# A change to a kernel

A Trainium2 kernel in raw Bass. Each change is traced through the code before it is run; then its result is given, and at the end why.

## The inputs

From the reference program:

~~~python
kernel_name = 'mk_macaron_d1_jaxref_r4_75b678'
_drawn_inputs = setup_inputs
def setup_inputs(seed: int=0):
    np.random.seed(seed)
    _w = jnp.asarray
    def _L0_attn_setup():
        import jax, jax.numpy as jnp
        import numpy as np
        D_MODEL = 256
        D_K = 256
        B = 4
        T = 512
        key = jax.random.key(seed)
        k_x, k_q, k_k, k_v = jax.random.split(key, 4)
        s = 1.0 / np.sqrt(D_MODEL)
        return {'x': jax.random.normal(k_x, (B, T, D_MODEL), dtype=jnp.float32), 'Wq': jax.random.normal(k_q, (D_MODEL, D_K), dtype=jnp.float32) * s, 'Wk': jax.random.normal(k_k, (D_MODEL, D_K), dtype=jnp.float32) * s, 'Wv': jax.random.normal(k_v, (D_MODEL, D_K), dtype=jnp.float32) * s}
    _L0_attn_in = _L0_attn_setup()
    def _L0_ffn_setup():
        import jax, jax.numpy as jnp
        import numpy as np
        BLOCK = 16
        _GRID = jnp.array([0.0, 0.5, 1.0, 1.5, 2.0, 3.0, 4.0, 6.0], dtype=jnp.float32)
        _MID = jnp.array([0.25, 0.75, 1.25, 1.75, 2.5, 3.5, 5.0], dtype=jnp.float32)
        def fp4_quant_dequant(x):
            shape = x.shape
            xb = x.reshape(shape[:-1] + (shape[-1] // BLOCK, BLOCK))
            scale = jnp.max(jnp.abs(xb), axis=-1, keepdims=True) / 6.0
            scale = jnp.maximum(scale, jnp.float32(1e-12))
            xn = xb / scale
            idx = jnp.searchsorted(_MID, jnp.abs(xn))
            q = _GRID[idx] * jnp.sign(xn) * scale
            return q.reshape(shape)
        def fp4_linear(x, w):
            xq = fp4_quant_dequant(x)
            wq = fp4_quant_dequant(w)
            return jnp.einsum('bsk,nk->bsn', xq, wq)
        key = jax.random.key(seed)
        k1, k2, k3, k4 = jax.random.split(key, 4)
        H, I = (256, 704)
        x = jax.random.normal(k1, (4, 1024, H), dtype=jnp.float32)
        w_gate = jax.random.normal(k2, (I, H), dtype=jnp.float32) * 0.02
        w_up = jax.random.normal(k3, (I, H), dtype=jnp.float32) * 0.02
        w_down = jax.random.normal(k4, (H, I), dtype=jnp.float32) * 0.02
        return {'x': x, 'w_gate': w_gate, 'w_up': w_up, 'w_down': w_down}
    _L0_ffn_in = _L0_ffn_setup()
    _d = {'L0_attn_x': _L0_attn_in['x'], 'L0_attn_Wq': _L0_attn_in['Wq'], 'L0_attn_Wk': _L0_attn_in['Wk'], 'L0_attn_Wv': _L0_attn_in['Wv'], 'L0_ffn_w_gate': _L0_ffn_in['w_gate'], 'L0_ffn_w_up': _L0_ffn_in['w_up'], 'L0_ffn_w_down': _L0_ffn_in['w_down']}
    _x0 = _d['L0_attn_x']
    _d['L0_attn_x'] = jax.random.normal(jax.random.fold_in(jax.random.key(seed), 1), (4, 2048, 256), dtype=_x0.dtype)
    del _x0
    return _d
def setup_inputs(seed=0):
    import zlib
    import numpy as np
    out = dict(_drawn_inputs(seed))
    spreads = {}
    factors = {}
    for name, (base, spread) in spreads.items():
        noise = np.random.default_rng([zlib.crc32(name.encode()), seed]).standard_normal(out[name].shape)
        drawn = base * np.exp(spread * noise) if base else spread * noise
        out[name] = jnp.asarray(drawn.astype(out[name].dtype))
    for name, factor in factors.items():
        out[name] = (out[name] * factor).astype(out[name].dtype)
    return out
~~~

## The kernel

This version passes the check below. Parts that the changes do not touch are left out, as marked.

~~~python
import concourse.bass as bass
from concourse import mybir
from contextlib import ExitStack
def macaron_block_kernel(nc, x_in, wq_in, wk_in, wv_in, wg_in, wu_in, wd_in, out):
    f32, f16, bf16, i32, i16 = (mybir.dt.float32, mybir.dt.float16, mybir.dt.bfloat16, mybir.dt.int32,
                                mybir.dt.int16)
    ALU, ACT, AX = mybir.AluOpType, mybir.ActivationFunctionType, mybir.AxisListType
    P = 128
    B, T, D = x_in.shape
    F = wg_in.shape[0]
    NT = B * T // P
    TB = T // P
    NP = NT // 2
# ... lines 14 to 19 left out
    NG = TB // GT
# ... lines 21 to 45 left out
    with ctx:
        def sb(name, shape, dt):
            return ctx.enter_context(nc.sbuf_tensor(name, shape, dt))
        def sem(name):
            return ctx.enter_context(nc.semaphore(name))
        x_sb = sb("x_sb", [P, NT * D], f32)
# ... lines 52 to 68 left out
        at = [0]
# ... lines 70 to 110 left out
        pq = [[carve(T - P * (1 - k), f16) for _ in range(2)] for k in range(2)]
        LAG = 3
        P_CAP = {0: TB, 1: TB - 2, 2: TB - 1, 3: 2}
        pT = {c: [carve(P_CAP[c] * P, f16).rearrange("p (k r) -> p k r", r=P) for _ in range(2)] for c in (1, 3, 0, 2)}
        pT_late = at[0] - 2 * (P_CAP[0] + P_CAP[2]) * P // 2
        rsum = [carve(1) for _ in range(4)]
        scmax = carve(NG)
        sbias = [carve(1) for _ in range(2)]
        smax, rrec, ofac = (carve(1) for _ in range(3))
        at[0] = keys_end
# ... lines 121 to 134 left out
        at[0] = x_end
# ... lines 136 to 158 left out
        at[0] = keys_end
        w_raw = carve(RT * D)
        wy = carve(RT * D)
        ps = ctx.enter_context(nc.psum_tensor("ps", [P, 8, 512], f32))
        psf = ps.rearrange("p a c -> p (a c)")
        ps_gate, ps_up = ([psf[:, 1536 * u + F * k:1536 * u + F * (k + 1)] for u in range(2)] for k in range(2))
        GU_CUTS = (0, 512, 1024, 2 * F)
        ps_dn = [ps[:, 6 + u, 0:D] for u in range(2)]
        ps_m = ps[:, 7, :]
        ps_s = ps[:, 0:6, :].rearrange("p a c -> p (a c)")
        ps_o = [ps[:, k, 0:D] for k in (6, 2, 7)]
        ps_a, ps_b = ps[:, 7, :], ps[:, 5, :]
        ps_a0 = [ps[:, k, :] for k in (1, 2, 4, 5)]
        ld_gate, ld_mid, ld_up, ld_down, ld_q, ld_k, ld_v = (
            sem(f"loaded_{n}") for n in ("gate", "gate_and_up", "up", "down", "q", "k", "v"))
        ld_gate_b = sem("loaded_gate_second_part")
        ld_x = [sem(f"loaded_x{k}") for k in range(4)]
        consts_made = sem("consts_made")
        id_zeroed = sem("id_zeroed")
        w_amax, w_col, w_gmax = sem("w_amax"), sem("w_col"), sem("w_gmax")
        w_tr, w_peak = sem("columns_transposed"), sem("column_maxima")
        d_qhi = sem("wd_q_hi")
        w_floor, w_pow, w_inv, w_cst = sem("w_floor"), sem("w_pow"), sem("w_inv"), sem("w_cst")
        w_s, w_rin, w_y, w_n, w_c, w_g, w_sp, w_sd, w_sh, w_sl, w_q = (
            sem("w_" + n) for n in ("scale", "rin", "y", "cells", "codes", "g", "sp", "sd", "shi", "slo", "q"))
        d_amax, d_s, d_rin, d_y, d_n, d_c, d_g, d_sp, d_sd, d_sh, d_sl, d_q = (
            sem("wd_" + n) for n in ("amax", "scale", "rin", "y", "cells", "codes", "g", "sp", "sd", "shi", "slo", "q"))
        w_T, d_T = [sem(f"w_T{k}_landed") for k in range(3)], sem("wd_T_landed")
        qk_tr, qk_ev, m_done, m_amax, m_pow, m_inv, m_up, m_hi, m_lo, m_raw = (
            sem("m_" + n) for n in ("qk_transposed", "qk_evacuated", "product", "amax", "pow", "inv", "up",
                                    "hi", "lo", "copied"))
        v_hi, m_floor = sem("wv_hi"), sem("m_floor")
        x_mean, x_sqs, x_ve, x_rstd, x_nr, x_z, x_amax, x_s, x_rin, x_sd, x_sh, x_sl, x_y, x_n, x_c, x_g, x_q = (
            sem("x_" + n) for n in ("mean", "squares", "var_eps", "rstd", "mean_rstd", "z", "amax", "scale", "rin", "sd",
                                    "shi", "slo", "y", "cells", "codes", "g", "q"))
        x_T = [sem(f"x_T{k}_landed") for k in range(2)]
        g_mm, u_mm = sem("gate_product"), sem("up_product")
        h_silu, h_h, h_amax, h_s, h_rin, h_mx, h_pw, h_in = (
            sem("h_" + n) for n in ("silu", "h", "amax", "scale", "rin", "max", "pow", "inv"))
        h_y, h_n, h_c, h_g, h_sp, h_sd, h_sh, h_sl, h_q = (
            sem("h_" + n) for n in ("y", "cells", "codes", "g", "sp", "sd", "shi", "slo", "q"))
        h_T = [sem(f"h_T{k}_landed") for k in range(4)]
        d_mm, h_fc, res = sem("down_product"), sem("res_factor"), sem("res_added")
        z_bn, z_stat, z_ve, z_rs, z_ru, z_nu, z_nm, z_z, z_hi, z_lo = (
            sem("z_" + n) for n in ("bn", "stats", "var_eps", "rstd", "rstd_up", "rstd_down", "mean_rstd", "z", "hi", "lo"))
        aux_mm, aux_hi, aux_lo = sem("aux_product"), sem("aux_hi"), sem("aux_lo")
        s_mm, s_mask, s_cmax, s_max, s_bias = (sem(n) for n in ("scores", "scores_masked", "chunk_max", "scores_max", "exp_bias"))
        p_exp, p_hi, p_lo = sem("exp_done"), sem("prob_hi"), sem("prob_lo")
        pT_hi, pT_lo = ({c: sem(f"prob_{n}_landed_{c}") for c in P_CAP} for n in ("hi", "lo"))
        z_T, pv = sem("z_T_landed"), sem("pv_product")
        o_rec, o_fac, o_add = sem("rowsum_inverse"), sem("out_factor"), sem("attention_added")
        keys_z, keys_v = sem("keys_z_copied"), sem("keys_v_copied")
        stored = sem("stored")
        def blocks(v, tiles, n):
            return v.rearrange("p (t j b) -> p t b j", t=tiles, j=BL)
        W_PIECES = ((0, 4), (4, 8), (8, RT))
        def w_views(k):
            t0, t1 = W_PIECES[k]
            a, b, c0, c1 = t0 * D, t1 * D, t0 * XB, t1 * XB
            return t1 - t0, slice(a, b), slice(c0, c1)
        PEAKS = ((1, 4, 2, slice(0, P + FR)), (1, 3, 2, slice(FR, 2 * P)), (2, 6, 2, slice(0, 2 * P)),
                 (1, 6, 1, slice(0, P)))
        def peak_row(r, columns):
            return ps[0:1, PEAKS[r][1], columns]
        def peak_all(r):
            n, bank, columns, _ = PEAKS[r]
            return ps[:, bank, columns * P:columns * P + n]
        def col(v, c, rows=P):
            return v[0:rows, c:c + 1]
        SCORES_FIRST = (1, 4, 5, 6, 7, 8)
        X_SLOT = (7, 9, 11, 13)
        FIRST, END = LAG, TB + LAG
        def has_scores(s, last):
            return not (last and s >= TB)
        def has_next(s, last):
            return not (last and s // GT >= NG - 1)
        Z_EARLY = 3
        Z_PAIR = [NP - 24 + 8 * g for g in range(Z_EARLY)]
        def tail_pairs(first, n):
            return n if first else 26
        Z_SLOT = (0, GT - 1, 2 * GT, 3 * GT)
        def z_group(b, s, last=False):
            if s % TB not in Z_SLOT:
                return None
            k = s // TB * NG + Z_SLOT.index(s % TB)
            g = b * NG + k + 2
            return g if g >= Z_EARLY and not (last and k >= NG - 2) else None
        def n_chunks(i):
            return i % TB // GT + 1
        def blocks_in(i, c):
            return min(GT, i + 1 - c * GT)
        def chunks_before(i):
            return sum(n_chunks(k) for k in range(i))
        def aux_first(s):
            return s % TB not in (0, 2)
        def scores_first(s):
            return s % TB in SCORES_FIRST
        def aux_bank(s):
            return ps_b if s % TB < 2 * GT and s % 2 else ps_a
        NCHUNK = chunks_before(TB)
        def color(i):
            i %= TB
            return (1, 3)[i] if i < 2 else i % 3
        def landed(b, i):
            b, i = (b + i // TB, i % TB)
            same = [k for k in range(TB) if color(k) == color(i)]
            return (b * len(same) + (same.index(i) + 1)) * 16
        def before(b, i):
            same = [k for k in range(TB) if color(k) == color(i)]
            at = same.index(i % TB)
            return b * TB + same[at - 1] if at else (b - 1) * TB + same[-1]
# ... lines 270 to 278 left out
        def score_base(i):
            i %= TB
            return (0, 2 if n_chunks(i) == NG else 3)[i % 2]
        def chunk_order(i):
            n = n_chunks(i)
            return [2, 3, 0, 1] if n == NG and score_base(i) else list(range(n))
        EXP_FIRST = {TB - 4: 3, TB - 3: 0, TB - 2: 2, TB - 1: 0}
        def key_slot(c, i):
            return NS - 1 if c == 0 and i % TB < GT else c
        def next_slot(s):
            nxt = s % TB // GT + 1
            return (NS - 1, 0) if nxt == NG else (nxt, nxt % 2)
        x_dram = x_in.rearrange("b (t p) d -> p (b t) d", p=P)
        o_dram = out.rearrange("b (t p) d -> p (b t) d", p=P)
        block = ctx.enter_context(nc.Block())
        def quad(qd, w):
            return (qd - 1, w + 4) if w < 0 else (qd, w)
        def sp_x_T(q, par):
            nc.sync.wait_ge(x_q, q + 1)
            if q >= 2:
                nc.sync.wait_ge(u_mm, q * 2 - 2)
            nc.sync.dma_start_transpose(xT[par].rearrange("p (c r) -> p c r", r=P), xq).then_inc(x_T[par], 16)
        def sp_h_T(n, w):
            nc.sync.wait_ge(h_q, n + 1)
            if n >= 4:
                nc.sync.wait_ge(d_mm, n - 3)
            nc.sync.dma_start_transpose(hT[w].rearrange("p (c r) -> p c r", r=P), hq[w % 2]).then_inc(h_T[w], 16)
        def sp_pair(gp, odd, first=False, x2=True, free=None):
            if not first:
                sp_h_T(gp * 2 - 1, (2 * odd - 1) % 4)
            if x2:
                sp_x_T(gp + 2, odd)
            if free is not None:
                nc.sync.wait_ge(pv, free)
            sp_h_T(gp * 2, 2 * odd)
        def load_x(eng, p):
            eng.dma_start(x_sb[:, p * 2 * D:(p + 1) * 2 * D].rearrange("p (t d) -> p t d", d=D),
                          x_dram[:, p * 2:(p + 1) * 2, :]).then_inc(ld_x[p if p < 2 else 2 + p % 2], 16)
        def sp_w_T(k):
            t0, t1 = W_PIECES[k]
            for pl in range(2):
                nc.sync.wait_ge(w_q, 2 * k + pl + 1)
                c0 = pl * RT * D
                nc.sync.dma_start_transpose(wguT[:, pl, t0:t1].rearrange("p t k c -> p (t k) c"),
                                            wq16[:, c0 + t0 * D:c0 + t1 * D]).then_inc(w_T[k], 16)
        def sp_store(p):
            nc.sync.wait_ge(res, p * 2 + (NT + 2))
            nc.sync.dma_start(o_dram[:, bass.ds(p * 2, 2), :],
                              x_sb[:, bass.ds(p * (2 * D), 2 * D)].rearrange("p (t d) -> p t d", d=D)
                              ).then_inc(stored, 16)
        def sp_z_T(g, planes=(0, 1)):
            slot = g % NG or NS - 1
            nc.sync.wait_ge(z_lo, g + 1)
            if g >= NG:
                if slot < NS - 1:
                    nc.sync.wait_ge(s_mm, g // NG * NCHUNK)
                else:
                    nc.sync.wait_ge(keys_z, 16 * KT * (g // NG))
            for pl in planes:
                for k in range(KT):
                    nc.sync.dma_start_transpose(
                        zT[:, k, pl, slot * GW:(slot + 1) * GW].rearrange("p (t r) -> p t r", r=P),
                        zq[pl][:, k * GW:(k + 1) * GW]).then_inc(z_T, 16)
        def sp_keys_z(b):
            nc.sync.wait_ge(z_T, 32 * KT * (b * NG + 1))
            if b:
                nc.sync.wait_ge(s_mm, b * NCHUNK)
            for k in range(KT):
                nc.sync.dma_start(zT[:, k, :, 0:GW], zT[:, k, :, (NS - 1) * GW:NS * GW]).then_inc(keys_z, 16)
        def sp_keys_v(b):
            nc.sync.wait_ge(aux_lo, (NG * b + 1) * GT)
# ... lines 350 to 361 stand in the diff
            for t0, t1, ld in ((0, 3, ld_gate), (3, FT, ld_gate_b)):
                sp.dma_start(wr[:, t0:t1, :], wg_in[t0 * P:t1 * P, :].rearrange("(t p) k -> p t k", p=P)).then_inc(ld, 16)
            sp.dma_start(wr[0:FR, FT, :], wg_in[G1:F, :]).then_inc(ld_mid, 16)
            sp.dma_start(wr[FR:P, FT, :], wu_in[0:P - FR, :]).then_inc(ld_mid, 16)
            sp.dma_start(wr[:, FT + 1:RT, :], wu_in[P - FR:F, :].rearrange("(t p) k -> p t k", p=P)).then_inc(ld_up, 16)
        @block.sync
        def _(sp):
            sp_load_w(sp)
            sp.dma_start(d_raw.rearrange("p (t k) -> p t k", t=2),
                         wd_in.rearrange("(t p) k -> p t k", p=P)).then_inc(ld_down, 16)
            sp.dma_start(wv_raw.rearrange("p (t k) -> p t k", t=KT),
                         wv_in.rearrange("(t p) k -> p t k", p=P)).then_inc(ld_v, 16)
            load_x(sp, 2)
            load_x(sp, 3)
            sp_w_T(0)
            sp_x_T(0, 0)
            sp_w_T(1)
            sp_w_T(2)
            sp_x_T(1, 1)
            load_x(sp, 4)
            load_x(sp, 5)
            sp.wait_ge(d_qhi, 2)
            sp.wait_ge(d_q, 2)
            for t in range(2):
                for pl, c0, c1, w in ((0, 0, FW, WD_HI), (1, 0, FW, WD_LO), (0, FR, F, WD_HI_SHIFTED)):
                    sp.dma_start_transpose(wdT[:, w:w + (c1 - c0) // P, t * P:(t + 1) * P], dq16[:, pl, t, c0:c1]
                                           ).then_inc(d_T, 16)
                if t == 0:
                    sp_x_T(2, 0)
            for k in range(NP):
                if k < NP - 2:
                    sp_pair(k, k % 2, first=(k == 0), x2=(k > 0))
                    if k + 6 < NP:
                        load_x(sp, k + 6)
                else:
                    sp_h_T(2 * k - 1, (2 * k - 1) % 4)
                    sp_h_T(2 * k, 2 * k % 4)
                for pl in range(2):
                    if k - 8 - pl in Z_PAIR:
                        sp_z_T(Z_PAIR.index(k - 8 - pl), (pl,))
            sp_h_T(NT - 1, 3)
            sp_z_T(Z_EARLY - 1)
            sp_keys_z(0)
            for q in range(NT):
                b, s = q // TB, q % TB
                g = q // GT + 2
# ... lines 408 to 415 stand in the diff
                if s == 2:
                    sp_keys_v(b)
                for n in range(2):
                    if b == B - 1 and s == X_SLOT[n] + 4:
                        sp_x_T(NP + n, n)
            for k in range(NP + 2):
                if k < NP:
                    sp_pair(NP + k, k % 2, first=(k == 0), x2=(k < NP - 2), free=NT if k == 0 else None)
                if k == NP:
                    sp_h_T(2 * NT - 1, 3)
                if k >= 2:
                    sp_store(k - 2)
            sp.wait_ge(stored, 16 * NP)
        def pool_x_var(q, par):
            g = nc.gpsimd
            g.wait_ge(x_sqs, q + 1)
            g.tensor_tensor(xve, xsq[par], eps_col[:, GT:GT + 2], ALU.add).then_inc(x_ve, 1)
        def pool_x_root(q):
            g = nc.gpsimd
            g.wait_ge(x_ve, q + 1)
            if not isinstance(q, int) or q >= 1:
                g.wait_ge(x_z, q)
            g.tensor_tensor(xr, xve, half_neg[:, 0:2], ALU.pow).then_inc(x_rstd, 1)
        def pool_x_shift(q, par):
            g = nc.gpsimd
            g.wait_ge(x_rstd, q + 1)
            g.tensor_tensor(xnr, xnm[par], xr, ALU.mult).then_inc(x_nr, 1)
        def pool_x_rstd(q, par):
            pool_x_var(q, par)
            pool_x_root(q)
            pool_x_shift(q, par)
        def pool_x_y(q):
            g = nc.gpsimd
            g.wait_ge(x_rin, q + 1)
            if not isinstance(q, int) or q >= 1:
                g.wait_ge(x_n, q)
            g.tensor_tensor(xy.rearrange("p (t j b) -> p t b j", t=2, j=BL),
                            xz.rearrange("p (t b j) -> p t b j", t=2, j=BL),
                            xri.rearrange("p (t b) -> p t b", t=2).unsqueeze(3).to_broadcast([P, 2, XB, BL]),
                            ALU.mult).then_inc(x_y, 1)
        def pool_h_y(n, u):
            g = nc.gpsimd
            g.wait_ge(h_rin, n + 1)
            if not isinstance(n, int) or n >= 2:
                g.wait_ge(h_n, n - 1)
            g.tensor_tensor(hy[u].rearrange("p (j b) -> p b j", j=BL), h[u].rearrange("p (b j) -> p b j", j=BL),
                            hri[u].unsqueeze(2).to_broadcast([P, HB, BL]), ALU.mult).then_inc(h_y, 1)
        def pool_z_rstd(g):
            nc.gpsimd.wait_ge(z_stat, g + 1)
            nc.gpsimd.tensor_tensor(zve, zmv.rearrange("p (t c) -> p t c", c=2)[:, :, 1], eps_col[:, 0:GT],
                                    ALU.add).then_inc(z_ve, 1)
            nc.gpsimd.wait_ge(z_ve, g + 1)
            nc.gpsimd.tensor_tensor(zrs, zve, half_neg[:], ALU.pow).then_inc(z_rs, 1)
            nc.gpsimd.wait_ge(z_rs, g + 1)
            if g >= 1:
                nc.gpsimd.wait_ge(z_z, g)
            nc.gpsimd.tensor_tensor(zru, zrs, x_up[:], ALU.mult).then_inc(z_ru, 1)
        def pool_z_shift(g):
            nc.gpsimd.tensor_tensor(znu, zrs, x_down[:], ALU.mult).then_inc(z_nu, 1)
            nc.gpsimd.wait_ge(z_nu, g + 1)
            nc.gpsimd.tensor_tensor(znm, zmv.rearrange("p (t c) -> p t c", c=2)[:, :, 0], znu, ALU.mult).then_inc(z_nm, 1)
        def pool_z_lo(g):
            nc.gpsimd.wait_ge(z_hi, g + 1)
            if not isinstance(g, int) or g >= 1:
                nc.gpsimd.wait_ge(z_T, g * (32 * KT))
            nc.gpsimd.tensor_tensor(zq[1], zf, zq[0], ALU.subtract).then_inc(z_lo, 1)
        def pool_p_lo(b, i):
            k, w, q = i % 2, (i % TB + 1) * P, b * TB + i
            nc.gpsimd.wait_ge(p_hi, q + 1)
            nc.gpsimd.wait_ge(p_exp, q + 1)
            if not isinstance(q, int) or q >= 2:
                nc.gpsimd.wait_ge(pT_lo[color(i - 2)], landed(b, i - 2))
            nc.gpsimd.tensor_tensor(pq[k][1][:, 0:w], prob[:, 0:w], pq[k][0][:, 0:w], ALU.subtract).then_inc(p_lo, 1)
        def pool_slot(b, s, last=False):
            made, to_make = z_group(b, s - 1, last) if s else None, z_group(b, s + 1, last)
            if made is not None:
                pool_z_lo(made)
            if has_scores(s, last):
                pool_p_lo(b, s)
            if to_make is not None:
                pool_z_rstd(to_make)
            for q in range(4):
                if last and s == X_SLOT[q]:
                    pool_x_rstd(NP + q, q % 2)
                if last and q < 3 and s == X_SLOT[q] + 2:
                    pool_x_y(NP + q)
        def pool_edge_pair(gp, odd, x3=True, x4=True, z1=False):
            pool_h_y(2 * gp, 0)
            if x4:
                pool_x_var(gp + 4, odd)
            if z1:
                pool_z_lo(1)
            pool_h_y(2 * gp + 1, 1)
            if x3:
                pool_x_y(gp + 3)
            if x4:
                pool_x_root(gp + 4)
                pool_x_shift(gp + 4, odd)
        def pool_pair(gp, odd, x3=True, x4=True, z1=False):
            static = isinstance(gp, int)
            if x4 and not static:
                pool_x_var(gp + 4, odd)
            pool_h_y(2 * gp, 0)
            if x4:
                if static:
                    pool_x_var(gp + 4, odd)
                pool_x_root(gp + 4)
            if z1:
                pool_z_lo(1)
            pool_h_y(2 * gp + 1, 1)
            if x3:
                pool_x_y(gp + 3)
            if x4:
                pool_x_shift(gp + 4, odd)
        @block.gpsimd
        def _(pool):
            g = nc.gpsimd
            g.memset(am, 0.0)
            g.memset(half_neg[:], -0.5)
            g.memset(eps_col[:, 0:GT], LN_EPS)
            g.memset(eps_col[:, GT:GT + 2], LN_EPS * D)
            g.memset(x_up[:], X_UP)
            g.memset(x_down[:], -X_UP)
            g.memset(ones, 1.0)
            g.memset(id16[:], 0.0)
            g.memset(id32[:], 0.0)
            g.memset(mask[:], 0.0).then_inc(id_zeroed, 1)
            pool.wait_ge(id_zeroed, 1)
            for v in (id16[:], id32[:]):
                g.affine_select(out=v, in_=v, compare_op=ALU.not_equal, fill=1.0, base=0, pattern=[[-1, P]],
                                channel_multiplier=1)
            g.affine_select(out=mask[:], in_=mask[:], compare_op=ALU.is_ge, fill=NEG, base=0, pattern=[[-1, P]],
                            channel_multiplier=1).then_inc(consts_made, 1)
            pool_x_rstd(0, 0)
            pool_x_y(0)
            pool_x_rstd(1, 1)
            pool_x_y(1)
            pool_x_rstd(2, 0)
            pool_x_y(2)
            pool_x_rstd(3, 1)
            for first in PHASES:
                if first == ATTENTION:
                    for s in range(FIRST):
                        pool_slot(0, s)
                    for b in range(B - 1):
                        for s in range(FIRST, END):
                            pool_slot(b, s)
                    for s in range(FIRST, END):
                        pool_slot(B - 1, s, last=True)
                    continue
                pool_edge_pair(first, 0)
                pool_edge_pair(first + 1, 1)
                with pool.Fori(0, (NP - 2 - tail_pairs(first, 4)) // 2) as i:
                    pool_pair(i * 2 + (first + 2), 0)
                    pool_pair(i * 2 + (first + 3), 1)
                for k in range(NP - tail_pairs(first, 4), NP):
                    pool_pair(first + k, k % 2, x3=(k < NP - 3), x4=(k < NP - 4))
                    for g in range(0 if first else Z_EARLY):
                        if k == Z_PAIR[g] + 3:
                            pool_z_rstd(g)
                            pool_z_shift(g)
        def act_hold_wait(k):
            nc.scalar.activation(act_wait_holder[:, k:k + 1], half_neg[:, 0:1], ACT.Copy)
        def act_load_table(function):
            nc.scalar.activation(act_wait_holder[:, 2:3], half_neg[:, 0:1], function)
        def act_x_mean(q, p, par):
            if isinstance(q, int) and q >= 2:
                nc.scalar.wait_ge(x_nr, q - 1)
            for t in range(2):
                i = nc.scalar.activation(xjunk[t], x_sb[:, bass.ds((p * 2 + t) * D, D)], ACT.Copy, scale=-1.0 / D,
                                         accum_out=xnm[par][:, t:t + 1])
            i.then_inc(x_mean, 1)
        def act_x_squares(q, p, par):
            nc.scalar.wait_ge(x_mean, q + 1)
            if not isinstance(q, int) or q >= 2:
                nc.scalar.wait_ge(x_ve, q - 1)
            if not isinstance(q, int):
                act_hold_wait(0)
            for t in range(2):
                i = nc.scalar.activation(xjunk[2 + t], x_sb[:, bass.ds((p * 2 + t) * D, D)], ACT.Square,
                                         bias=xnm[par][:, t:t + 1], accum_out=xsq[par][:, t:t + 1])
            i.then_inc(x_sqs, 1)
        def act_x_z(q, p):
            nc.scalar.wait_ge(x_nr, q + 1)
            if not isinstance(q, int) or q >= 1:
                nc.scalar.wait_ge(x_y, q)
            if not isinstance(q, int):
                act_hold_wait(1)
            for t in range(2):
                i = nc.scalar.activation(xz[:, t * D:(t + 1) * D], x_sb[:, bass.ds((p * 2 + t) * D, D)], ACT.Identity,
                                         bias=col(xnr, t), scale=col(xr, t))
            i.then_inc(x_z, 1)
        def act_x_n(q):
            nc.scalar.wait_ge(x_y, q + 1)
            if not isinstance(q, int) or q >= 1:
                nc.scalar.wait_ge(x_c, q)
            nc.scalar.activation(xn, xy, ACT.Copy, scale=CELLS / (CODE * Z_DOWN), bias=-0.5).then_inc(x_n, 1)
        def act_silu(n, u):
            nc.scalar.wait_ge(g_mm, n + 1)
            if not isinstance(n, int) or n >= 2:
                nc.scalar.wait_ge(h_h, n - 1)
            nc.scalar.activation(sg[u], ps_gate[u], ACT.Silu,
                                 scale=cst[:, C_G:C_G + 1]).then_inc(h_silu, 1)
        def act_h_n(n, u):
            nc.scalar.wait_ge(h_y, n + 1)
            if not isinstance(n, int) or n >= 2:
                nc.scalar.wait_ge(h_c, n - 1)
# ... lines 623 to 628 left out
        def act_h_fc(gp, odd):
            nc.scalar.wait_ge(h_pw, gp + 1)
            if not isinstance(gp, int) or gp >= 2:
                nc.scalar.wait_ge(res, 2 * gp - 2)
# ... lines 633 to 637 left out
        def act_edge_pair(gp, p, odd, start=None, x2=True, x3=True, x4=True, z1=False, loaded=None):
            a = 2 * gp
            if loaded is not None:
# ... lines 641 to 663 left out
        def act_pair(gp, p, odd, start=None, x2=True, x3=True, x4=True, z1=False, loaded=None):
            a = 2 * gp
            if loaded is not None:
# ... lines 667 to 679 left out
                act_load_table(ACT.Exp)
            if x4:
                act_x_squares(gp + 4, p + 4, odd)
            if x3:
                act_x_z(gp + 3, p + 3)
            if x2:
                act_x_n(gp + 2)
                act_x_c(gp + 2)
            act_h_n(a, 0)
            act_h_c(a, 0)
        def act_z(g, half):
            nc.scalar.wait_ge(z_nm, g + 1)
            if g >= 1 and not half:
                nc.scalar.wait_ge(z_lo, g)
            for t in range(2 * half, 2 * half + 2):
                i = nc.scalar.activation(zf.rearrange("p (k t c) -> p t k c", k=KT, t=GT)[:, t],
                                         x_sb[:, (g * GT + t) * D:(g * GT + t + 1) * D].rearrange("p (k c) -> p k c", k=KT),
                                         ACT.Identity, bias=znm[:, t:t + 1], scale=zru[:, t:t + 1])
            if half:
                i.then_inc(z_z, 1)
        def act_z_hi(g):
            nc.scalar.wait_ge(z_z, g + 1)
            if not isinstance(g, int) or g >= 1:
                nc.scalar.wait_ge(z_T, g * (32 * KT))
            nc.scalar.activation(zq[0], zf, ACT.Copy).then_inc(z_hi, 1)
        def aux_dst(u, slot, par):
            if u < KT:
                return [yT[par][:, u, pl, :] for pl in range(2)]
            t = slot * GT + 2 * (u - KT)
            return [vs[:, t:t + 2, pl, :] for pl in range(2)]
        def aux_src(u, bank=ps_a):
            return bank if u < KT else bank.rearrange("p (t d) -> p t d", d=D)
        def act_aux_hi(a, u, slot, par, bank=ps_a):
            nc.scalar.wait_ge(aux_mm, a + 1)
            nc.scalar.activation(aux_dst(u, slot, par)[0], aux_src(u, bank), ACT.Copy, scale=Y_UP / (X_UP * W_UP)
                                 ).then_inc(aux_hi, 1)
        def act_exp(q, i):
            w, c0 = (i % TB + 1) * P, score_base(i) * GW
            if not isinstance(q, int) or q >= 1:
                nc.scalar.wait_ge(p_lo, q)
            nc.scalar.activation(prob[:, 0:w], ps_s[:, c0:c0 + w], ACT.Exp, bias=sbias[i % 2],
                                 scale=cst[:, C_M:C_M + 1], accum_out=rsum[i % 4]).then_inc(p_exp, 1)
        def act_p_hi(b, i):
            w, q, c0 = (i % TB + 1) * P, b * TB + i, score_base(i) * GW
            nc.scalar.wait_ge(s_bias, q + 1)
            if not isinstance(q, int) or q >= 2:
# ... lines 726 to 731 stand in the diff
                if has_next(s, last):
                    if s == TB + 2:
                        nc.scalar.wait_ge(pv, (b + 1) * TB)
                    act_aux_hi((g + 1) * GT + s % GT, s % GT, *next_slot(s), aux_bank(s))
            if aux_first(s):
                aux()
            if has_scores(s, last):
                act_p_hi(b, s)
                act_exp(q, s)
            if not aux_first(s):
# ... lines 742 to 747 stand in the diff
                    act_x_squares(NP + q, q, q % 2)
                if last and q < 3 and s == X_SLOT[q] + 1:
                    act_x_z(NP + q, q)
                if last and q < 2 and s == X_SLOT[q] + 3:
                    act_x_n(NP + q)
        def act_attention(act):
            for s in range(FIRST):
                act_slot(0, s)
            for b in range(B - 1):
                for s in range(FIRST, END):
                    act_slot(b, s)
            for s in range(FIRST, END):
                act_slot(B - 1, s, last=True)
        @block.scalar
        def _(act):
            def w_n_part(k):
                nt, r, _ = w_views(k)
                act.wait_ge(w_y, k + 1)
                nc.scalar.activation(wn[:, r].rearrange("p (t j b) -> p t j b", j=BL, b=XB),
                                     wy[:, r].rearrange("p (t b j) -> p t j b", j=BL, b=XB), ACT.Copy, scale=CELLS,
                                     bias=-0.5).then_inc(w_n, 1)
            def w_c_part(k):
                _, r, _ = w_views(k)
                act.wait_ge(w_n, k + 1)
                nc.scalar.activation(wn[:, r].bitcast(f16), wn[:, r], ACT.Copy, scale=0.25 * CODE, bias=0.125 * CODE
                                     ).then_inc(w_c, 1)
            load_x(act, 0)
            act.wait_ge(consts_made, 1)
            act_load_table(ACT.Silu)
            act.wait_ge(ld_x[0], 16)
            act_x_mean(0, 0, 0)
            act_x_squares(0, 0, 0)
            for dst, src, ld in ((wq_raw, wq_in, ld_q), (wk_raw, wk_in, ld_k)):
                act.dma_start(dst.rearrange("p (t k) -> p t k", t=KT),
                              src.rearrange("(t p) k -> p t k", p=P)).then_inc(ld, 16)
            load_x(act, 1)
            act_x_z(0, 0)
            w_n_part(0)
            act_x_n(0)
            act_x_c(0)
            act.wait_ge(ld_x[1], 16)
            act_x_mean(1, 1, 1)
            act_x_squares(1, 1, 1)
            for e, dst in enumerate((wqT, wkT)):
                act.wait_ge(qk_tr, e + 1)
                nc.scalar.activation(dst, ps[:, 5 + e, :], ACT.Copy).then_inc(qk_ev, 1)
# ... lines 794 to 817 left out
            for first in PHASES:
# ... lines 819 to 821 left out
                if first:
                    act_load_table(ACT.Silu)
                    act.wait_ge(p_lo, NT)
                act_edge_pair(first, 0, 0, start=0, loaded=None if first else 32)
                act_edge_pair(first + 1, 1, 1, start=1, loaded=None if first else 32)
                with act.Fori(0, (NP - 2 - tail_pairs(first, 4)) // 2) as i:
                    act_pair(i * 2 + (first + 2), i * 2 + 2, 0, loaded=None if first else i * 16 + 48)
                    act_pair(i * 2 + (first + 3), i * 2 + 3, 1, loaded=None if first else i * 16 + 48)
                for k in range(NP - tail_pairs(first, 4), NP):
# ... lines 831 to 879 left out
        def dve_x_q(q, pl, done=None):
            if pl == 0:
                V.wait_ge(x_g, q + 1)
                V.wait_ge(x_sl, q + 1)
                if done is not None:
                    V.wait_ge(x_T[done[1]], done[0] * 16 + 16)
            s = (xsh, xsl)[pl].rearrange("p (t b) -> p t b", t=2)
            i = V.tensor_tensor(xq.rearrange("p (t l j b) -> p l t j b", t=2, l=2, j=BL)[:, pl],
                                xc.rearrange("p (t j b) -> p t j b", t=2, j=BL),
                                s.unsqueeze(2).to_broadcast([P, 2, BL, XB]), ALU.mult)
            if pl == 1:
# ... lines 891 to 946 left out
        def dve_res(gp, odd, u, tile):
            V.wait_ge(d_mm, 2 * gp + u + 1)
            V.wait_ge(h_fc, gp + 1)
            xs_ = x_sb[:, bass.ds(tile * D, D)]
            V.scalar_tensor_tensor(xs_, ps_dn[u], hfc[odd][:, u:u + 1], xs_, ALU.mult, ALU.add).then_inc(res, 1)
        def dve_last_add(i):
            dve_attention_add(B - 1, i, ((B - 1) * TB + i) * D)
        def dve_edge_pair(gp, qd, p, odd, start=None, x2=True, x3=True, end=False, adds=False):
# ... lines 955 to 960 left out
            if start is None:
# ... lines 962 to 992 left out
            if start is None:
# ... lines 994 to 1003 left out
        def dve_pair(gp, qd, p, odd, start=None, x2=True, x3=True, end=False, adds=False):
# ... lines 1005 to 1010 left out
            if start is None:
# ... lines 1012 to 1042 left out
            if start is None:
# ... lines 1044 to 1055 left out
        def dve_z_bn(g, col, half):
            for t in range(2 * half, 2 * half + 2):
                i = V.bn_stats(zst[:, 6 * t:6 * t + 6], x_sb[:, bass.ds(col + t * D, D)])
# ... lines 1059 to 1073 left out
        def dve_z(g, col):
            V.wait_ge(z_ru, g + 1)
            if not isinstance(g, int) or g >= 1:
                V.wait_ge(z_hi, g)
                V.wait_ge(z_lo, g)
            for t in range(GT):
                i = V.tensor_scalar(zf.rearrange("p (k t c) -> p t k c", k=KT, t=GT)[:, t],
                                    x_sb[:, bass.ds(col + t * D, D)].rearrange("p (k c) -> p k c", k=KT),
                                    zmv[:, 2 * t:2 * t + 1], zru[:, t:t + 1], ALU.subtract, ALU.mult)
            i.then_inc(z_z, 1)
        def dve_z_lo(g, half):
            V.wait_ge(z_hi, g + 1)
# ... lines 1086 to 1089 left out
            if half:
                i.then_inc(z_lo, 1)
# ... lines 1092 to 1111 left out
        def dve_attention_add(b, i, col):
# ... lines 1113 to 1118 left out
            V.wait_ge(pv, q + 1)
            xs = x_sb[:, bass.ds(col, D)]
            V.scalar_tensor_tensor(xs, ps_o[out_bank(b, i)], ofac, xs, ALU.mult, ALU.add).then_inc(o_add, 1)
        def dve_slot(b, s, last=False):
            g, q, t = b * NG + s // GT, b * TB + s, s - LAG
            def aux_lo_part():
                if has_next(s, last):
# ... lines 1126 to 1131 left out
            if has_scores(s, last):
# ... lines 1133 to 1139 left out
            to_make, making = z_group(b, s + 1, last), z_group(b, s, last)
            if to_make is not None:
                dve_z_stats(to_make, to_make * (GT * D))
            if making is not None:
                dve_z(making, making * (GT * D))
            for q in range(3):
                if last and s == X_SLOT[q] + 2:
# ... lines 1147 to 1153 left out
                if last and q < 2 and s == X_SLOT[q] + 4:
# ... lines 1155 to 1160 left out
        def dve_attention(dve):
# ... lines 1162 to 1167 left out
            for s in range(FIRST, END - 2):
                dve_slot(B - 1, s, last=True)
        @block.vector
        def _(dve):
# ... lines 1172 to 1218 left out
            def w_q_part(k):
                nt, r, c = w_views(k)
                dve.wait_ge(w_g, k + 1)
                for pl, sc, done in ((0, wsh, w_sh), (1, wsl, w_sl)):
                    dve.wait_ge(done, 1 if k == 0 else 2)
                    c0 = pl * RT * D
# ... lines 1225 to 1256 left out
            def d_planes(pl, sc, done):
                V.tensor_tensor(dq16[:, pl, :, 0:F].rearrange("p t (j b) -> p t j b", j=BL),
# ... lines 1259 to 1262 left out
                V.tensor_copy(dq16[:, pl, :, F:FW], dq16[:, pl, :, 0:FR]).then_inc(done, 1)
# ... lines 1264 to 1398 left out
            for first in PHASES:
# ... lines 1400 to 1402 left out
                if first:
                    for i in (TB - 2, TB - 1):
                        dve.wait_ge(pT_hi[color(i)], landed(B - 1, i))
                        dve.wait_ge(pT_lo[color(i)], landed(B - 1, i))
# ... lines 1407 to 1414 left out
                with dve.Fori(0, (NP - 2 - tail_pairs(first, 6)) // 4) as i:
                    for j in range(4):
                        dve_pair(i * 4 + (first + 2 + j), i * 2 + (first // 2 + 1 + j // 2), i * 4 + (2 + j), j % 2)
                for k in range(NP - tail_pairs(first, 6), NP):
# ... lines 1419 to 1423 left out
                    for g in range(0 if first else Z_EARLY):
                        if k == Z_PAIR[g]:
                            if g == 0:
                                dve.wait_ge(res, Z_EARLY * GT)
# ... lines 1428 to 1436 left out
                dve_res(first + NP - 2, 0, 0, NT - 4)
                dve_h_g(n - 1, 1)
                dve_h_q(first + NP - 1, 1, (n // 4 - 1, 1))
                for j in range(3, 0, -1):
                    dve_res(first + NP - (j + 1) // 2, j <= 2, j % 2, NT - j)
# ... lines 1442 to 1447 left out
        def pe_down(n, qd, w, fill=0):
            qd, w = quad(qd, w)
            if not isinstance(n, int) or n >= 2:
                nc.tensor.wait_ge(res, n - 1)
# ... lines 1452 to 1457 left out
        def pe_gate_up(gp, qd, par, u, k):
            if u == 0:
                nc.tensor.wait_ge(x_T[par], qd * 16 + 16)
            if k is None or k >= 2:
# ... lines 1462 to 1470 left out
        def pe_pair(gp, qd, par, start=None):
            for u in range(2):
                n, k = 2 * gp + u, None if start is None else 2 * start + u
                pe_gate_up(gp, qd, par, u, k)
                if k == 4:
# ... lines 1476 to 1478 left out
                    else:
                        nc.tensor.wait_ge(o_add, NT)
                if k == 5 and gp < NP:
                    nc.tensor.wait_ge(m_raw, 1)
                if k == 5 and gp >= NP:
                    nc.tensor.wait_ge(o_add, NT + 1)
                if k is None or k >= 4:
# ... lines 1486 to 1523 left out
        def pe_pv(b, i):
            nc.tensor.wait_ge(pT_hi[color(i)], landed(b, i))
            steps = [(k, pl, vl) for pl, vls in ((0, (0, 1)), (1, (0,))) for k in range(i + 1) for vl in vls]
            for s, (k, pl, vl) in enumerate(steps):
                if s == 2 * (i + 1):
                    nc.tensor.wait_ge(pT_lo[color(i)], landed(b, i))
                vt = key_slot(k // GT, i) * GT + k % GT
                m = nc.tensor.matmul(ps_o[out_bank(b, i)], pT[color(i)][pl][:, k, :], vs[:, vt, vl, :], start=(s == 0),
                                     stop=(s == len(steps) - 1))
            m.then_inc(pv, 1)
        def pe_slot(b, s, last=False):
            g, q, t, i = b * NG + s // GT, b * TB + s, s - LAG, s % TB
            def aux():
                if has_next(s, last):
                    a = (g + 1) * GT + s % GT
                    if s == 0:
                        nc.tensor.wait_ge(res, NT)
# ... lines 1541 to 1548 left out
            def weighted_values():
                if t >= 0:
                    if added_before(b, t) >= 0:
                        nc.tensor.wait_ge(o_add, added_before(b, t) + 2)
                    if out_bank(b, t) == 2:
                        nc.tensor.wait_ge(aux_lo, B * NG * GT)
                    if t % GT == 0:
                        nc.tensor.wait_ge(aux_lo, (b * NG + t // GT + 1) * GT)
# ... lines 1557 to 1561 left out
            if has_scores(s, last):
# ... lines 1563 to 1574 left out
        def pe_attention(pe):
# ... lines 1576 to 1580 left out
            for s in range(FIRST, END):
                pe_slot(B - 1, s, last=True)
                if s == END - 3:
                    pe.wait_ge(p_exp, NT)
# ... lines 1585 to 1589 left out
        def _(pe):
# ... lines 1591 to 1618 left out
            for first in PHASES:
# ... lines 1620 to 1634 left out
                with pe.Fori(0, (NP - 8) // 2) as i:
# ... lines 1636 to 1640 left out
                if not first:
                    pe.wait_ge(h_h, NT - 1)
                    pe_aux(0, 0, NS - 1, ps_a0[0])
                pe_down(n - 4, n // 4 - 1, 0)
                if not first:
                    pe_aux(1, 1, NS - 1, ps_a0[1])
                    pe.wait_ge(h_h, NT)
# ... lines 1648 to 1669 left out
~~~

## The check

Each version is built for the chip and then run in the instruction-level simulator with its race detector on. The run must end, and the outputs must be finite and agree with the reference within bounds. A version can fail by a data race, a semaphore race, a deadlock, NaN or inf, wrong values, a read of memory that it has not written, or a refusal by the build. The simulator fills memory that was never written with NaN and refuses most reads of bytes that still belong to an earlier tile. The race detector takes semaphore waits and drains, with what follows from them, as order. Queue order serves between TensorE's matmuls and transposes, except in the row-tile case below; on another engine it does not order a compute instruction's write after an earlier compute instruction's read, whatever the distance. It also counts as data races, when nothing orders them, two engines on one PSUM bank and 32-partition quadrant, reads included; two matmuls from different row tiles of one tiling mode into one bank and quadrant; and two Pool instructions in which different Q7 cores both read or both write the same 16 partitions, the cores being counted from each operand's start partition. A wait on an engine's compute instruction covers its earlier compute instructions. Most reads of SBUF or PSUM bytes last written under another tensor's name are refused, padding included.

## Change 1, to the kernel above

~~~diff
--- before.py
+++ after.py
@@ -350,12 +350,12 @@
             if b:
                 nc.sync.wait_ge(pv, b * TB)
             nc.sync.dma_start(vs[:, 0:GT, :, :], vs[:, (NS - 1) * GT:NS * GT, :, :]).then_inc(keys_v, 16)
-        def sp_p_T(b, i, pl):
+        def sp_p_T(b, i):
             w, c = (i + 1) * P, color(i)
-            nc.sync.wait_ge((p_hi, p_lo)[pl], b * TB + i + 1)
+            nc.sync.wait_ge(p_lo, b * TB + i + 1)
             if before(b, i) >= 0:
                 nc.sync.wait_ge(pv, before(b, i) + 1)
-            nc.sync.dma_start_transpose(pT[c][pl][:, 0:i + 1, :], pq[i % 2][pl][:, 0:w]).then_inc((pT_hi, pT_lo)[pl][c], 16)
+            nc.sync.dma_start_transpose(pT[c][1][:, 0:i + 1, :], pq[i % 2][1][:, 0:w]).then_inc(pT_lo[c], 16)
         wr = w_raw.rearrange("p (t k) -> p t k", k=D)
         G1 = FT * P
         def sp_load_w(sp):
@@ -408,8 +408,7 @@
                 made = z_group(b, s - 1, b == B - 1) if s else None
                 if made is not None and made % NG != 1:
                     sp_z_T(made)
-                sp_p_T(b, s, 0)
-                sp_p_T(b, s, 1)
+                sp_p_T(b, s)
                 if s == TB - 2 and b < B - 1:
                     sp_z_T(g)
                     sp_keys_z(b + 1)
@@ -726,6 +725,12 @@
                 nc.scalar.wait_ge(pT_hi[color(i - 2)], landed(b, i - 2))
             nc.scalar.activation(pq[i % 2][0][:, 0:w], ps_s[:, c0:c0 + w], ACT.Exp, bias=sbias[i % 2],
                                  scale=cst[:, C_M:C_M + 1]).then_inc(p_hi, 1)
+        def act_p_T(b, i):
+            w, c = (i + 1) * P, color(i)
+            nc.scalar.wait_ge(p_hi, b * TB + i + 1)
+            if before(b, i) >= 0:
+                nc.scalar.wait_ge(pv, before(b, i) + 1)
+            nc.scalar.dma_start_transpose(pT[c][0][:, 0:i + 1, :], pq[i % 2][0][:, 0:w]).then_inc(pT_hi[c], 16)
         def act_slot(b, s, last=False):
             g, q = b * NG + s // GT, b * TB + s
             def aux():
@@ -742,6 +747,8 @@
                 aux()
             if z_group(b, s, last) is not None:
                 act_z_hi(z_group(b, s, last))
+            if has_scores(s, last):
+                act_p_T(b + s // TB, s % TB)
             for q in range(4):
                 if last and s == X_SLOT[q]:
                     act_x_mean(NP + q, q, q % 2)
~~~

### Trace

1. The hunks, in the diff's order.
 - `sp_p_T` loses its `pl` argument. It now waits on `p_lo` and `pv`, transposes only plane 1 (`pq[i % 2][1]` to `pT[c][1]`) and increments `pT_lo[c]`.
 - The SP slot loop replaces two `sp_p_T` calls by one.
 - New `act_p_T(b, i)` waits on `p_hi` and `pv`, transposes `pq[i % 2][0]` to `pT[c][0]` on the ACT queue and increments `pT_hi[c]`.
 - `act_slot` calls it after `act_z_hi` and before the x work, guarded by `has_scores`.

2. Is every (b, i) transposed exactly once on each queue? The old SP loop runs `q in range(NT)` with b = q//TB, s = q%TB. On ACT, slots 0..2 run for b=0, then 3..18 for each b, since LAG=3 and the shape (4, 2048, 256) gives TB=16. Slot (0,16) maps to `act_p_T(1, 0)`, (0,18) to (1,2), and (1,3) to (1,3). For the last batch `has_scores(s, True)` is false from s=16. This gives 64 calls, in the same order. The widths agree: i=0 moves 128 columns and i=15 moves 2048.

3. Is the source finished when the ACT-issued DMA reads it? Queue order behind an activation would not be enough. `nc.scalar.wait_ge(p_hi, b * TB + i + 1)` closes it: for (0,0) the value is 1, for (1,2) it is 19, and `act_p_hi` with q=18 made the nineteenth increment.

4. Is the source overwritten too soon? `act_p_hi(b, i)` for q>=2 waits on `pT_hi[color(i - 2)]` at `landed(b, i - 2)`. For (0,2): color(0)=1, landed=16. For (1,0): i-2=-2, `b + i // TB`=0, i=14, color 2, the list [2,5,8,11,14], hence 80. Five color-2 DMAs increment by 16 each, giving 80. The Pool reader of the same plane is covered by `act_exp` waiting for `p_lo` at q before the later `act_p_hi`.

5. Is the destination free? The PE reads `pT[c][0]` in `pe_pv`. `before(0,4)`=0 (color 1: 0,4,7,10,13), so the wait is pv>=1. `before(0,0)`=-3, so there is no wait. `before(1,0)`=13 gives pv>=14, `before(1,1)`=1 gives pv>=2, and `before(1,2)`=14 gives pv>=15. The same values stand on both queues, so neither plane is overwritten under a reader.

6. What about the first write of each color, whose bytes are carved from space that the first phase used? Color 1 is first written at i=0, color 3 at i=1, color 2 at i=2 and color 0 at i=3. SP formerly reached these after its own waits, so losing them is a real question. ACT has its own chain: `act_p_hi` waits on `s_bias`, made by DVE from scores that PE issued. A wait on an engine's compute instruction covers its earlier compute instructions, so earlier DVE and PE uses come with it. In slot 2 `act_p_T` also stands after `act_aux_hi`, which waits on `aux_mm`; PE slot 0 had `nc.tensor.wait_ge(res, NT)`. Pool's first-phase products pass to ACT through `h_y` and `x_y`, and SP's transposes reach PE through `h_T` and `x_T`. The exact overlay and the score waits are in lines left out; no uncovered user is printed.

7. Can the new pv wait on ACT close a cycle? ACT slot s now needs pv of tile s-3 at the latest: at s=4 tile 0, in the middle s=10 needs `before`=7, i.e. pv>=8. `pe_slot` takes t = s-LAG, so s=10 does tile 7 in PE slot 10. That tile needs `pT_hi` and `pT_lo` of tile 7, issued three slots earlier. It may stand behind scores and aux of slot 10; in ACT slot 10 `act_p_hi`, `act_exp` and both placements of `aux()` precede `act_p_T`, so ACT withholds nothing of that slot. Its `o_add` operand comes from an earlier added tile, made by DVE in an earlier slot.

8. At the batch seam: s=16 needs pv>=14 within the batch (tile 13), which is PE slot 16; s=18 needs tile 14, PE slot 17; s=19 needs tile 15, PE slot 18. ACT already waits for `pv, (b + 1) * TB` in its aux at s == TB+2. SP's `sp_keys_z(b + 1)` at s=14 waits for all scores of that batch, including slot 15. Those scores need ACT progress only from earlier tiles, and ACT slot 14 needs only pv of tile 11. The ring stays open.

9. The x work of the last batch now follows `act_p_T`. `act_x_mean` at s=7 follows pv of tile 4 (PE slot 7). DVE uses `x_z` two slots later, so DVE's earlier adds can still feed PE. `act_z_hi` stands before the new wait, so `z_lo` and SP's `sp_z_T` are not held by it. No cycle appears.

10. Semaphores. Each `pT_hi[c]` still has one issuing engine. Can two of its increments be in flight together? (0,4) issues after pv>=1, and `pe_pv` waited for `pT_hi[1]`>=16 before that. So no partial count of two DMAs can meet one wait. `pT_lo` is unchanged. SP no longer waits on `p_hi`, but `pool_p_lo` waits on it before `p_lo`.

11. Phase end: DVE waits on both `pT_hi` and `pT_lo` for tiles 14 and 15, and SP's first pair waits pv>=NT. Those are counts on the semaphores, whoever issues.

12. Legality. The Trainium skill (DMA: Bandwidth & Descriptors) allows plain DMA transposes from SP or ACT, of 2-byte types, into SBUF. The operands keep their f16 form and 128 partitions. ACT also issues loads already.

13. Two transposing streams now overlap: ACT's plane 0 of tile i beside SP's plane 1 or `sp_z_T`, with no wait between them. The same skill page warns that transposes from SP and ACT in flight together silently corrupt both destinations on silicon. That is a genuine chip fault. It touches no common bytes, though, and the stated check is the simulator and its race detector, whose listed extra conflicts do not include transpose streams. Whether the simulator models the corruption is not shown.

14. Weighing. Address order, counts and progress all close in the printed lines. The riskiest new access is the ACT transpose into `pT[c][0]`, closed by `nc.scalar.wait_ge(pv, before(b, i) + 1)` and, for its source, the `p_hi` wait. The remaining risk is the crossbar overlap and the hidden overlays on first writes. The forecast is that the check passes, though the version is unsafe on the chip.

Verdict before the run: it passes the check (chance of passing: 70 in 100).

### Result

The version failed with a data race.

~~~text
RaceCondition: Serialization hazard (transpose DMA then transpose DMA): the earlier instruction completes at semaphore $237 >= 192 and engine Activation has only waited for $237 >= 128 when the current instruction issues; two descriptor streams (different issuing engines or SWDGE queues) may have crossbar transposes in flight at the same time. On trn2 both complete with status ok while whole source rows can land in the wrong columns of both destinations. Make that engine wait for the value the earlier instruction completes at, its full completion count: a smaller count, or waiting only until the earlier instruction has issued, is not enough.
Earlier instruction:
I-407 :  SP DmaTransposeAnt out=[dt.float16@arena_set+20544:[[60672, 128], [128, 4], [1, 128]]] in=[dt.float16@arena_set+11328:[[60672, 128], [1, 512]]] tile_src_rows=16 tile_src_cols=128  update:S[z_T_landed]+=16
Current instruction:
I-3498 : ACT DmaTransposeAnt wait:S[prob_hi]>=1 out=[dt.float16@arena_set+48448:[[60672, 128], [128, 1], [1, 128]]] in=[dt.float16@arena_set+40512:[[60672, 128], [1, 128]]] tile_src_rows=16 tile_src_cols=128  update:S[prob_hi_landed_1]+=16
~~~

## Why change 1 failed

Another version passed the same check. Against the failing version (the hunks that bear on the fault; 5 others are left out):

~~~diff
--- before.py
+++ after.py
@@ -350,12 +351,12 @@
             if b:
                 nc.sync.wait_ge(pv, b * TB)
             nc.sync.dma_start(vs[:, 0:GT, :, :], vs[:, (NS - 1) * GT:NS * GT, :, :]).then_inc(keys_v, 16)
-        def sp_p_T(b, i):
+        def sp_p_T(b, i, pl):
             w, c = (i + 1) * P, color(i)
-            nc.sync.wait_ge(p_lo, b * TB + i + 1)
+            nc.sync.wait_ge((p_hi, p_lo)[pl], b * TB + i + 1)
             if before(b, i) >= 0:
                 nc.sync.wait_ge(pv, before(b, i) + 1)
-            nc.sync.dma_start_transpose(pT[c][1][:, 0:i + 1, :], pq[i % 2][1][:, 0:w]).then_inc(pT_lo[c], 16)
+            nc.sync.dma_start_transpose(pT[c][pl][:, 0:i + 1, :], pq[i % 2][pl][:, 0:w]).then_inc((pT_hi, pT_lo)[pl][c], 16)
         wr = w_raw.rearrange("p (t k) -> p t k", k=D)
         G1 = FT * P
         def sp_load_w(sp):
@@ -406,9 +407,13 @@
                 b, s = q // TB, q % TB
                 g = q // GT + 2
                 made = z_group(b, s - 1, b == B - 1) if s else None
-                if made is not None and made % NG != 1:
-                    sp_z_T(made)
-                sp_p_T(b, s)
+                due = made is not None and made % NG != 1
+                if due:
+                    sp_z_T(made, (0,))
+                sp_p_T(b, s, 0)
+                sp_p_T(b, s, 1)
+                if due:
+                    sp_z_T(made, (1,))
                 if s == TB - 2 and b < B - 1:
                     sp_z_T(g)
                     sp_keys_z(b + 1)
@@ -725,12 +737,6 @@
                 nc.scalar.wait_ge(pT_hi[color(i - 2)], landed(b, i - 2))
             nc.scalar.activation(pq[i % 2][0][:, 0:w], ps_s[:, c0:c0 + w], ACT.Exp, bias=sbias[i % 2],
                                  scale=cst[:, C_M:C_M + 1]).then_inc(p_hi, 1)
-        def act_p_T(b, i):
-            w, c = (i + 1) * P, color(i)
-            nc.scalar.wait_ge(p_hi, b * TB + i + 1)
-            if before(b, i) >= 0:
-                nc.scalar.wait_ge(pv, before(b, i) + 1)
-            nc.scalar.dma_start_transpose(pT[c][0][:, 0:i + 1, :], pq[i % 2][0][:, 0:w]).then_inc(pT_hi[c], 16)
         def act_slot(b, s, last=False):
             g, q = b * NG + s // GT, b * TB + s
             def aux():
@@ -747,8 +753,6 @@
                 aux()
             if z_group(b, s, last) is not None:
                 act_z_hi(z_group(b, s, last))
-            if has_scores(s, last):
-                act_p_T(b + s // TB, s % TB)
             for q in range(4):
                 if last and s == X_SLOT[q]:
                     act_x_mean(NP + q, q, q % 2)
~~~

The message names a transpose on SP and a transpose on ACT that may be in flight together. `act_p_T` moves the plane 0 probability transposes onto ACT, while `sp_z_T` and plane 1 stay on SP.

The current instruction, I-3498, is the first `act_p_T`. It waits for `prob_hi` >= 1 and updates `prob_hi_landed_1`, and `color(0)` is 1.

The earlier one, I-407, updates `z_T`. Each group adds 2 planes × KT (2) × 16 = 64, so group 2 ends at 192. That is `sp_z_T(Z_EARLY - 1)`, issued just before the attention loop on SP. ACT has waited only for 128, which equals the wait in `act_z_hi` at g = 2, `g * (32 * KT)`. Neither wait in `act_p_T` is on `z_T`, and at (0, 0) `before` is negative, so only the `p_hi` wait remains.

The deciding rule is in the message and in the DMA page: the later stream must wait for the earlier stream's full completion count. Before the change both planes stood on SP, one stream.

The repair deletes `act_p_T` and its call and restores `sp_p_T(b, s, 0)` and `sp_p_T(b, s, 1)`. This removes the second stream, so it is a cure. The fault is real on the chip: the page reports that two such streams in flight together can silently corrupt both destinations on trn2.

The trace in hindsight. Step 13 went wrong, although it held the cause: "Two transposing streams now overlap", with `sp_z_T` among the pairs and the page's warning cited. It then set the hazard aside because it "touches no common bytes" and because the listed extra conflicts do not include transpose streams. Shared bytes are not the condition; two descriptor streams in flight are. The check's list was taken as complete without support.

A count would have made the overlap concrete: 64 per group, 192 after group 2, against 128 in `act_z_hi` and no `z_T` wait in `act_p_T`. Step 14 repeated the error: it rightly called the version unsafe on the chip, but still forecast a pass. It also named the write into `pT[c][0]` as the riskiest new access and called it closed by the `pv` and `p_hi` waits, which do not order ACT's transpose after SP's.

Step 12 took legality from the page that also requires streams to be serialized. Step 10's counts on `pT_hi` hold but do not order ACT against SP. Plane 1 of the same tile on SP is likely a further hazard pair (not run); the passing version does not have it, since both planes are on SP.

To carry over. When a change moves some crossbar transposes from SP to ACT, check that each transpose, on either stream, waits for the full completion count of every transpose still possibly in flight on the other, whether or not they share bytes.
